# A change to a kernel

A Trainium2 kernel in raw Bass. Each change is traced through the code before it is run; then its result is given, and at the end why.

## The inputs

The reference program's inputs, by name, type and shape:

~~~text
L0_attn_embeddings: float32 [8, 512, 128]
L0_attn_Wq: float32 [16, 128, 8]
L0_attn_bq: float32 [16, 8]
L0_attn_Wk: float32 [16, 128, 8]
L0_attn_bk: float32 [16, 8]
L0_attn_Wv: float32 [16, 128, 8]
L0_attn_bv: float32 [16, 8]
L0_attn_Wo: float32 [128, 128]
L0_attn_bo: float32 [128]
L0_ffn_gate_w: float32 [8, 128]
L0_ffn_gate_b: float32 [8]
L0_ffn_w1: float32 [8, 128, 176]
L0_ffn_b1: float32 [8, 176]
L0_ffn_w3: float32 [8, 128, 176]
L0_ffn_b3: float32 [8, 176]
L0_ffn_w2: float32 [8, 176, 128]
L0_ffn_b2: float32 [8, 128]
L0_ffn_sw1: float32 [128, 176]
L0_ffn_sb1: float32 [176]
L0_ffn_sw3: float32 [128, 176]
L0_ffn_sb3: float32 [176]
L0_ffn_sw2: float32 [176, 128]
L0_ffn_sb2: float32 [128]
L0_c: float32 [8, 128]
L0_wmod: float32 [128, 768]
L1_attn_W_qkv: float32 [128, 384]
L1_attn_b_qkv: float32 [384]
L1_attn_W_proj: float32 [128, 128]
L1_attn_b_proj: float32 [128]
L1_ffn_W_fc: float32 [512, 128]
L1_ffn_W_proj: float32 [128, 512]
L1_c: float32 [8, 128]
L1_wmod: float32 [128, 768]
~~~

## The kernel

This version passes the check below. Parts that the changes do not touch are left out, as marked.

~~~python
from contextlib import ExitStack
import concourse.bass as bass
from concourse import mybir
F32 = mybir.dt.float32
F32R = mybir.dt.float32r
BF16 = mybir.dt.bfloat16
U32 = mybir.dt.uint32
ALU = mybir.AluOpType
ACT = mybir.ActivationFunctionType
AX = mybir.AxisListType
P = 128
NBATCH, SEQ, D = 8, 512, 128
HEADS, DK = 16, 8
TILES = SEQ // P
GROUP = 4
GROUPS = HEADS // GROUP
# ... lines 17 to 26 left out
CH_SA, CH_CA, CH_GA, CH_SB, CH_CB, CH_GB = range(6)
Q_PARTS = (0, 0, 1, 1, 0, 2)
K_PARTS = (0, 1, 0, 1, 2, 0)
ROWS_H = 64
# ... lines 31 to 33 left out
DENS = 1
VW = 32
def offsets(*widths):
    at, where = 0, {}
    for name, width in widths:
# ... lines 39 to 49 left out
def semaphores(nc, ctx, phase, names):
    return {n: ctx.enter_context(nc.semaphore(f"{phase}_{n}")) for n in names.split()}
def wait_apart(s, eng, sem, value):
    eng.wait_ge(sem, value)
    if not isinstance(value, int):
        eng.sem_inc(s["apart"], 1)
def setup_phase(nc, dram, sb):
    x, ident = sb["x"], sb["ident"]
    with ExitStack() as ctx:
        def tile(name, shape, dt=F32):
            return ctx.enter_context(nc.sbuf_tensor(name, shape, dt))
        cT = tile("cT", [P, 2, NBATCH])
        half = tile("c_tanh", [P, 2, NBATCH])
        sil2 = tile("c_silu2", [P, 2, NBATCH])
        sil = tile("c_silu", [P, 2, NBATCH])
        wmod = tile("wmod", [P, 2, 6 * D])
        gsign = tile("gate_sign", [NBATCH, 4 * P])
# ... lines 67 to 73 stand in the diff
        @block.sync
        def _(sp):
            sp.dma_start(cT[:], dram["c"]).then_inc(s["c"], 16)
# ... lines 77 to 141 stand in the diff
            v.scalar_tensor_tensor(gabs[:], gsign[:], -1.0, src, ALU.add, ALU.mult).then_inc(s["chain"], 1)
            v.wait_ge(s["chain"], 3)
            v.tensor_scalar(gmax[:], gabs[:], GATE_MIN, None, ALU.max).then_inc(s["chain"], 1)
# ... lines 145 to 167 stand in the diff
        sp.wait_ge(s["ctx"], b)
    sp.dma_start(sb["den"][:], sb["Oev"][DENS::VW, :, :]).then_inc(s["compact"], 16)
    sp.dma_start(sb["ctxN"][:], sb["Oev"][0::VW // DK, :, :]).then_inc(s["gath"], 16)
def finish_recip(v, sb, s, b):
    v.wait_ge(s["compact"], 16 * (b + 1))
# ... lines 173 to 175 left out
def finish_spread(sp, sb, s, b):
# ... lines 177 to 181 left out
    for i in range(GROUP):
        sp.dma_start(sb["denB"][DK * GROUPS * i:DK * GROUPS * (i + 1), :],
                     sb["rdram"][GROUPS * i:GROUPS * (i + 1), :].unsqueeze(0).to_broadcast([DK, GROUPS, SEQ]))\
          .then_inc(s["dden"], 16)
def finish_context(v, sb, s, b):
    v.wait_ge(s["gath"], 16 * (b + 1))
    v.wait_ge(s["dden"], 16 * GROUP * (b + 1))
    v.tensor_tensor(sb["ctxT"][:], sb["ctxN"][:], sb["denB"][:], ALU.mult).then_inc(s["ctx"], 1)
def finish_weights(p, sb, s, layer, b):
# ... lines 191 to 193 left out
    p.tensor_tensor(sb["wog"][:], sb[f"wo{layer}"], gate[:, b, :], ALU.mult).then_inc(s["wog"], 1)
    p.tensor_tensor(sb["brow"][:], sb["bop"][:, layer, :], gate[0:1, b, :], ALU.mult).then_inc(s["wog"], 1)
def finish_project(pe, sb, s, b, bank):
    pe.wait_ge(s["ctx"], b + 1)
# ... lines 198 to 203 left out
def finish_add(v, sb, s, b, bank):
    xb = sb["x"][:, b * SEQ:(b + 1) * SEQ]
    v.tensor_tensor(xb, xb, bank, ALU.add).then_inc(s["xup"], 1)
def front_stats(v, sb, s, n):
    if n > 0:
        v.wait_ge(s["norm"], n)
    for t in range(TILES):
        last = v.bn_stats(sb["st"][:, t, :], sb["x"][:, n * SEQ + t * P:n * SEQ + (t + 1) * P])
    last.then_inc(s["veps"], 1)
def front_aggregate(v, sb, s, n):
    v.wait_ge(s["veps"], 3 * n + 1)
    for t in range(TILES):
        last = v.bn_aggr(sb["mv"][:, t, :], sb["st"][:, t, :])
    last.then_inc(s["veps"], 1)
    v.wait_ge(s["veps"], 3 * n + 2)
    v.tensor_scalar(sb["nmean"][:], sb["mv"][:, :, 0], -1.0, None, ALU.mult)
    v.tensor_scalar(sb["ve"][:], sb["mv"][:, :, 1], EPS, None, ALU.add).then_inc(s["veps"], 1)
def front_powers(p, sb, s, n):
    p.wait_ge(s["veps"], 3 * n + 3)
    p.tensor_tensor(sb["rstd"][:], sb["ve"][:], sb["mhalf"][:], ALU.pow).then_inc(s["rstd"], 1)
# ... lines 224 to 226 left out
        last = p.tensor_scalar(sb["xn"][:, t, :], sb["x"][:, n * SEQ + t * P:n * SEQ + (t + 1) * P],
                               sb["nmean"][:, t:t + 1], sb["rstd"][:, t:t + 1], ALU.add, ALU.mult)
    last.then_inc(s["norm"], 1)
def front_transpose(pe, sb, s, n, out):
    pe.wait_ge(s["norm"], n + 1)
    for t in range(TILES):
        last = pe.transpose(out[:, t * P:(t + 1) * P], sb["xn"][:, t, :], sb["ident"][:])
    last.then_inc(s["s_fill"], 1)
def front_project(pe, sb, s, layer, which, out):
    w, hT = sb[f"wqkv{layer}"], sb["hT"]
    if which == "v":
        for t in range(TILES):
            last = pe.matmul(out[:, t * P:(t + 1) * P], hT[:, t * P:(t + 1) * P], w[:, 2 * D:3 * D],
                             start=True, stop=True)
    else:
        last = pe.matmul(out, w[:, 0:D] if which == "q" else w[:, D:2 * D], hT[:], start=True, stop=True)
    last.then_inc(s["s_fill"], 1)
def front_hT(nc, sb, s, layer, n, src):
    nc.scalar.activation(sb["hT"][:], src, ACT.Identity, bias=sb["mods"][:, layer, 0, n:n + 1],
                         scale=sb["mods"][:, layer, 1, n:n + 1]).then_inc(s["s_read"], 1)
def front_qk(nc, sb, s, layer, which, src):
    i = "qk".index(which)
    bias = sb[f"bqk{layer}"][:, i:i + 1]
    nc.scalar.activation(sb["parts"][f"{which}0"][:], src, ACT.Identity, bias=bias)
    nc.scalar.activation(sb["full"][which][:], src, ACT.Identity, bias=bias).then_inc(s["s_read"], 1)
def front_v(nc, sb, s, n, src):
    nc.scalar.activation(sb["VP"][:, n % 2, :, :, 0::VW // DK], src.rearrange("p (t h d) -> p t h d", t=TILES, h=HEADS),
                         ACT.Copy).then_inc(s["s_read"], 1)
def front_split(p, sb, s, which, n):
    full, parts = sb["full"][which], sb["parts"]
    k = 2 * n + (1 if which == "q" else 2)
    p.tensor_tensor(full[:], full[:], parts[f"{which}0"][:], ALU.subtract).then_inc(s["r"], 1)
    p.wait_ge(s["r"], k)
    p.tensor_scalar(parts[f"{which}1"][:], full[:], 1.0, 0.0, ALU.mult, ALU.add).then_inc(s["p1"], 1)
    p.wait_ge(s["p1"], k)
    p.tensor_tensor(parts[f"{which}2"][:], full[:], parts[f"{which}1"][:], ALU.subtract).then_inc(s["p2"], 1)
def front_rows(sp, dram, sb, layer, half, sem):
    for r in range(2):
        sp.dma_start(sb["QP"][6 + r::DK, half], dram[f"spareq{layer}"][r]).then_inc(sem, 16)
        sp.dma_start(sb["KP"][6 + r::DK, half], dram[f"sparek{layer}"][r]).then_inc(sem, 16)
def front_stack(sp, sb, s, which, n, read):
    k = 2 * n + (1 + which)
    for part in range(3):
        if part == 0:
            sp.wait_ge(s["s_read"], read)
        elif part == 1:
            sp.wait_ge(s["p1"], k)
        else:
            sp.wait_ge(s["p2"], k)
        for r in range(6):
            if (Q_PARTS, K_PARTS)[which][r] == part:
                sp.dma_start(sb["QK"[which] + "P"][r::DK, n % 2, :, :], sb["parts"]["qk"[which] + str(part)][:])\
                  .then_inc(s["stacked" + "qk"[which]], 16)
def attention_phase(nc, dram, sb, layer):
    causal = layer == 0
    ph = f"at{layer}"
    VP, Oev = sb["VP"], sb["Oev"]
    QP, KP, idb = sb["QP"], sb["KP"], sb["idb"]
    with ExitStack() as ctx:
        def tile(name, shape, dt=F32):
            return ctx.enter_context(nc.sbuf_tensor(f"{ph}_{name}", shape, dt))
# ... lines 288 to 301 left out
        def bank(name, n=1):
            return ctx.enter_context(nc.psum_tensor(f"{ph}_{name}", [P, n, 512], F32))
# ... lines 304 to 307 left out
        mrow = [s[f"rows{g}"] for g in range(GROUPS)]
        block = ctx.enter_context(nc.Block())
        last_b = NBATCH - 1
        ALLG = NBATCH * GROUPS
        BPG = 6 if causal else 8
        LEAD = 11 if causal else 14
        BPB = BPG * GROUPS
        BEATS = BPB * NBATCH
        SHIFT = 0.0 if causal else ALIBI_SHIFT
        LN_AT, Q_AT, K_AT, V_AT, RECIP_AT, CTX_AT, OUT_AT = (
            (14, 17, 20, 6, 9, 17, 19) if causal else (24, 26, 28, 8, 10, 20, 22))
        CHUNKS = ({5: ((0, 0, 256),), 6: ((0, 256, 512),), 7: ((1, 128, 512),), 8: ((3, 384, 512),), 9: ((2, 256, 512),)}
                  if causal else
                  {6: ((0, 0, 256), (0, 256, 512)), 7: ((1, 0, 256),), 8: ((1, 256, 512),), 9: ((2, 0, 256),),
                   10: ((2, 256, 512),), 11: ((3, 0, 256),), 12: ((3, 256, 512),)})
        NCH = sum(len(c) for c in CHUNKS.values())
# ... lines 324 to 329 stand in the diff
        def slots_S(beat):
            if not 0 <= beat < BEATS:
                return []
            G, t = divmod(beat, BPG)
            if causal and t >= 4:
                return [("exp", G, t, t - 4)]
            return [("exp", G, t, 0), ("exp", G, t, 1)]
        def fills(beat):
            out = []
# ... lines 339 to 346 stand in the diff
            return out
        def chunks(beat):
            return [(beat - off) // BPG for off in CHUNKS if (beat - off) % BPG == 0 and 0 <= (beat - off) // BPG < ALLG], \
                   [off for off in CHUNKS if (beat - off) % BPG == 0 and 0 <= (beat - off) // BPG < ALLG]
# ... lines 351 to 357 left out
        for name in (("ln", 0), ("q", 0), ("k", 0), ("v", 0)):
            s_slot[name] = len(s_slot)
        for beat in range(-LEAD, END):
# ... lines 361 to 370 left out
        def _(pe):
            def open_S(name):
                n = s_slot[name]
                if n >= 3:
                    pe.wait_ge(s["s_read"], n - 2)
# ... lines 376 to 381 left out
            def norm_T(n):
                out = open_S(("ln", n))
                front_transpose(pe, sb, s, n, out)
            def project(which, n):
                out = open_S((which, n))
                pe.wait_ge(s["s_read"], s_slot[("ln", n)] + 1)
                front_project(pe, sb, s, layer, which, out)
            def max_T(G):
                out = open_S(("max", G))
                pe.wait_ge(s["nmx"], G + 1)
                pe.transpose(out[0:32, 0:P // 2].bitcast(BF16), nmx[:, G % 2].rearrange("p a c -> p (a c)"),
                             idb[:]).then_inc(s["s_fill"], 1)
            def max_score(G, t):
                b, g = divmod(G, GROUPS)
                out = open_M(("max", G, t))
                if g == 0 and t == 0:
                    if b == 0:
                        pe.wait_ge(s["const"], 64 if not causal else 96)
                    if b == 1:
                        pe.wait_ge(s["const2"], 64)
                    for which in range(2):
                        pe.wait_ge(pk[which], 96 * (b + 1))
                def piece(c, a, qt, at, first):
                    p0, hp = ROWS_H * c, 2 * g + a
                    width = (qt + 1) * P if causal else SEQ
# ... lines 407 to 412 left out
                elif t < 4:
                    qt = 3 - t // 2
                    for c in range(2):
                        rows = slice(ROWS_H * c, ROWS_H * (c + 1))
# ... lines 417 to 420 left out
                else:
                    qt = 5 - t
                    w = (qt + 1) * P
                    for c in range(2):
                        rows = slice(ROWS_H * c, ROWS_H * (c + 1))
# ... lines 426 to 431 left out
            def key_score(G, t, c):
# ... lines 433 to 450 left out
                last.then_inc(s["s_fill"], 1)
# ... lines 452 to 456 left out
            def values(G, off):
                b = G // GROUPS
                for kt, lo, hi in CHUNKS[off]:
                    pe.wait_ge(s["diag"], UNITS * G + UNIT_OF[kt] + 1)
                    if kt == 0 and lo == 0:
                        if G > 0:
                            pe.wait_ge(s["oev"], G)
                        if G % GROUPS == 0:
                            pe.wait_ge(s["s_read"], s_slot[("v", b)] + 1)
# ... lines 466 to 484 left out
            def start_spikes():
                out = open_S(("sln", 0))
                pe.wait_ge(spk["norm"], 1)
                for t in range(TILES):
                    last = pe.transpose(out[:, t * P:(t + 1) * P], sb["xn"][:, t, :], sb["ident"][:])
                last.then_inc(s["s_fill"], 1)
            def start_experts(name):
                out = open_S((name, 0))
                if name == "eln":
                    pe.wait_ge(ex["norm"], 1)
                    for t in range(TILES):
                        last = pe.transpose(out[:, t * P:(t + 1) * P], sb["xn"][:, t, :], sb["ident"][:])
                elif name == "elog":
                    pe.wait_ge(s["s_read"], s_slot[("eln", 0)] + 1)
# ... lines 499 to 501 left out
                else:
                    pe.wait_ge(ex["ch"], ROUTE_STEPS)
                    for t in range(TILES):
                        last = pe.transpose(out[0:ALL_EXP, t * P:(t + 1) * P], sb["route"]["rw"][:, t, :], sb["ident"][:])
                last.then_inc(s["s_fill"], 1)
# ... lines 507 to 516 stand in the diff
                for _, G, t, c in slots_S(beat):
                    key_score(G, t, c)
                for G, off in zip(*chunks(beat)):
                    values(G, off)
                for name in fills(beat):
                    if name[0] == "max":
                        max_T(name[1])
                    elif name[0] == "ln":
                        norm_T(name[1])
                    elif name[0][0] == "e":
                        start_experts(name[0])
                    elif name[0] == "sln":
                        start_spikes()
                    else:
                        project(*name)
# ... lines 532 to 534 left out
        def _(a):
            def filled(name):
                n = s_slot[name]
                a.wait_ge(s["s_fill"], n + 1)
                return Sb[:, n % 3, :]
            def read_hT(n):
                src = filled(("ln", n))
                front_hT(nc, sb, s, layer, n, src)
            def read_qk(which, n):
                src = filled((which, n))
                if n > 0:
                    a.wait_ge(pk["qk".index(which)], 96 * n)
                front_qk(nc, sb, s, layer, which, src)
            def read_v(n):
                src = filled(("v", n))
                if n >= 2:
                    a.wait_ge(s["pv"], NCH * GROUPS * (n - 1))
                front_v(nc, sb, s, n, src)
            def shift_rows(G):
                src = filled(("max", G))
                if G >= 2:
                    a.wait_ge(mrow[(G - 2) % GROUPS], 32 * ((G - 2) // GROUPS + 1))
                nc.scalar.activation(nrow[:, G % 2, :], src[0:32, 0:P // 2].bitcast(BF16), ACT.Copy)\
                  .then_inc(s["s_read"], 1)
            def exp(G, t, c):
# ... lines 560 to 570 left out
                nc.scalar.activation(dst, src, ACT.Exp).then_inc(s["s_read"], 1)
            def start_spikes():
                src = filled(("sln", 0))
                nc.scalar.activation(sb["hT"][:], src, ACT.Identity, bias=sb["mods"][:, 1, 2, 0:1],
                                     scale=sb["mods"][:, 1, 3, 0:1]).then_inc(s["s_read"], 1)
            def start_experts(name):
                src = filled((name, 0))
                if name == "eln":
                    nc.scalar.activation(sb["hT"][:], src, ACT.Identity, bias=sb["mods"][:, 0, 2, 0:1],
                                         scale=sb["mods"][:, 0, 3, 0:1]).then_inc(s["s_read"], 1)
                elif name == "elog":
                    nc.scalar.activation(sb["route"]["raw"][:], src[:, 0:TILES * EXPERTS].rearrange("p (t e) -> p t e", t=TILES),
                                         ACT.Copy).then_inc(s["s_read"], 1)
                else:
                    nc.scalar.activation(sb["rwT0"][:], src[0:ALL_EXP, :], ACT.Copy).then_inc(s["s_read"], 1)
            def read_O(G):
                b, g = divmod(G, GROUPS)
                a.wait_ge(s["pv"], NCH * (G + 1))
                if g == 0 and b > 0:
# ... lines 590 to 600 stand in the diff
                G, off = divmod(beat - OEV_AT, BPG)
                if off == 0 and 0 <= G < ALLG:
                    read_O(G)
                if causal and divmod(beat, BPB) == (4, 12):
# ... lines 605 to 611 left out
                for name in fills(beat):
                    if name[0] == "max":
                        shift_rows(name[1])
                    elif name[0] == "ln":
                        read_hT(name[1])
                    elif name[0] == "v":
                        read_v(name[1])
# ... lines 619 to 625 left out
        def _(v):
            def reduce_max(G, t):
# ... lines 628 to 634 left out
                elif t < 4:
# ... lines 636 to 641 left out
                                    src[:, :, 0:2 * (qt + 1) * P].rearrange("p c (a w) -> p c a w", a=2),
                                    AX.X, ALU.max).then_inc(s["m_read"], 1)
            def add_out(b):
                n = m_slot[("out", b)]
                v.wait_ge(s["m_fill"], n + 1)
# ... lines 647 to 663 stand in the diff
                if causal and (n, at) == (4, 3):
                    v.wait_ge(sb["experts_loaded"], 48)
                    v.tensor_scalar(sb["hi"]["w1"][:], sb["w_raw"]["w1"][:], 1.0, None, ALU.mult).then_inc(ex["hi1"], 1)
                if causal and (n, at) == (4, 15):
                    v.wait_ge(ex["hi1"], 1)
                    v.tensor_tensor(sb["lo"]["w1"][:], sb["w_raw"]["w1"][:], sb["hi"]["w1"][:].bitcast(F32), ALU.subtract)\
                     .then_inc(ex["lo1"], 1)
                if causal and (n, at) == (5, 3):
                    v.wait_ge(ex["hi3"], 1)
                    v.tensor_tensor(sb["lo"]["w3"][:], sb["w_raw"]["w3"][:], sb["hi"]["w3"][:].bitcast(F32), ALU.subtract)
                if causal and (n, at) == (6, 10):
                    expert_stats(v, sb, ex, 0)
                if causal and (n, at) == (6, 14):
                    v.wait_ge(s["s_fill"], s_slot[("ln", last_b)] + 1)
                    expert_normalise(v, sb, ex, 0)
                if causal and (n, at) == (6, 23):
                    v.wait_ge(s["s_read"], s_slot[("elog", 0)] + 1)
# ... lines 681 to 687 left out
                if not causal and (n, at) == (6, 12):
                    v.wait_ge(s["norm"], NBATCH)
                    spike_stats(v, sb, spk, 0)
                if not causal and (n, at) == (6, 16):
                    v.wait_ge(s["s_fill"], s_slot[("ln", last_b)] + 1)
# ... lines 693 to 695 left out
                if not causal and (n, at) == (7, 6):
                    v.wait_ge(s["s_fill"], s_slot[("sln", 0)] + 1)
# ... lines 698 to 703 left out
        def _(p):
            def normalise(n):
                if n > 0:
                    p.wait_ge(s["s_fill"], s_slot[("ln", n - 1)] + 1)
                front_normalise(p, sb, s, n)
            def split(which, n):
                p.wait_ge(s["s_read"], s_slot[(which, n)] + 1)
                front_split(p, sb, s, which, n)
            def shifts(G):
                p.wait_ge(s["m_read"], m_slot[("max", G, BPG - 1)] + 1)
                if G >= 2:
                    p.wait_ge(s["s_fill"], s_slot[("max", G - 2)] + 1)
                top = mx[:, G % 2].rearrange("p c a t -> p (c a t)")
                p.tensor_scalar(nm32[:, G % 2, :], top, -1.0, SHIFT, ALU.mult, ALU.add)
                p.tensor_scalar(nmx[:, G % 2, 0, :], top, -1.0, SHIFT, ALU.mult, ALU.add).then_inc(s["nm0"], 1)
# ... lines 719 to 721 left out
            def decayed(n):
                p.wait_ge(s["s_read"], s_slot[("v", n)] + 1)
                cols = VD[:, n % 2, :, :, 0::VW // DK]
                p.tensor_tensor(cols, VP[:, n % 2, 0:TILES - 1, :, 0::VW // DK],
                                decay[:].unsqueeze(1).unsqueeze(3).to_broadcast([P, TILES - 1, HEADS, DK]),
                                ALU.mult).then_inc(s["vd"], 1)
            def diagonal(G, u):
                if not causal:
                    p.wait_ge(s["s_read"], s_slot[("exp", G, 2 * u + 1, 1)] + 1)
                    g = G % GROUPS
                    blocks = E[:, u, :, u * P:(u + 1) * P]
                    p.tensor_tensor(blocks, blocks, factor[:, GROUP * g:GROUP * (g + 1), :], ALU.mult)\
                     .then_inc(s["diag"], 1)
                    return
                p.wait_ge(s["s_read"], s_slot[("exp", G, 2 * u + 1, 1)] + 1)
                if u == 0:
                    diags = (E0[:, G % 2, :, 0:P],)
                elif u == 1:
                    diags = (E13[:, G % 2, :, 0:P], E13[:, G % 2, :, SEQ - P:SEQ])
                else:
                    diags = (E2[:, G % 2].rearrange("p c (a q) -> p (c a) q", a=2)[:, :, 0:P],)
                for blocks in diags:
# ... lines 744 to 755 stand in the diff
                for half in range(2):
                    p.tensor_scalar(VD[:, half, :, :, DENS], decay[:].unsqueeze(1).to_broadcast([P, TILES - 1, HEADS]),
                                    1.0, 0.0, ALU.mult, ALU.add)
                decayed(0)
            for beat in range(-LEAD, END + 2):
                if beat >= 2 and (beat - 2) % 2 == 0:
                    G, t = divmod(beat - 2, BPG)
                    if G < ALLG:
                        diagonal(G, t // 2)
                n, at = divmod(beat, BPB)
# ... lines 766 to 778 stand in the diff
                if causal and (n, at) == (6, 12):
                    expert_powers(p, sb, ex, 0)
                if causal and (n, at) == (6, 18):
                    p.wait_ge(s["s_read"], s_slot[("eln", 0)] + 1)
                    expert_split(p, sb, ex, 0, sb["h_hi0"][:], sb["h_lo0"][:])
                if not causal and at == V_AT + 1 and 1 <= n + 1 <= last_b:
                    decayed(n + 1)
                if at == OUT_AT + 3 and 0 <= n <= last_b:
                    if n == 0 and causal:
                        p.wait_ge(sb["gates_ready"], 16)
                    finish_weights(p, sb, s, layer, n)
        @block.sync
        def _(sp):
            def stack(n, which):
                if n >= 2:
                    sp.wait_ge(s["s_fill"], done_S(n - 2))
                front_stack(sp, sb, s, which, n, s_slot[("qk"[which], n)] + 1)
            def send_rows(G):
                b, g = divmod(G, GROUPS)
                sp.wait_ge(s["s_read"], s_slot[("max", G)] + 1)
                for part in range(2):
# ... lines 800 to 824 stand in the diff
                    for name in ("wfc", "wproj"):
                        sp.dma_start(sb[name][:], dram[name]).then_inc(spk["load"], 16)
                if b == last_b - 1 and causal:
                    sp.wait_ge(ex["lo1"], 1)
                    sp.dma_start(sb["w_raw"]["w1"][:], dram["sel"]).then_inc(ex["sel"], 16)
                if b > 0:
                    finish_gather(sp, sb, s, b - 1)
                send_rows(GROUPS * b + 2)
                if b > 0:
                    finish_spread(sp, sb, s, b - 1)
                send_rows(GROUPS * b + 3)
                if b < last_b:
                    send_rows(GROUPS * b + 4)
def expert_stats(v, sb, s, bn):
    r = sb["route"]
    for t in range(TILES):
        last = v.bn_stats(r["st"][:, t, :], sb["x"][:, bn * SEQ + t * P:bn * SEQ + (t + 1) * P])
# ... lines 842 to 844 left out
        last = v.bn_aggr(r["mv"][:, t, :], r["st"][:, t, :])
    last.then_inc(s["stats"], 1)
    v.wait_ge(s["stats"], 2 * bn + 2)
    v.tensor_scalar(r["ve"][:], r["mv"][:, :, 1], EPS, None, ALU.add).then_inc(s["veps"], 1)
def expert_powers(p, sb, s, bn):
    p.wait_ge(s["veps"], bn + 1)
    p.tensor_tensor(sb["route"]["rstd"][:], sb["route"]["ve"][:], sb["mhalf"][:], ALU.pow).then_inc(s["rstd"], 1)
# ... lines 852 to 854 left out
        last = v.tensor_scalar(sb["xn"][:, t, :], sb["x"][:, bn * SEQ + t * P:bn * SEQ + (t + 1) * P],
                               sb["route"]["mv"][:, t, 0:1], sb["route"]["rstd"][:, t:t + 1], ALU.subtract, ALU.mult)
    last.then_inc(s["norm"], 1)
def expert_split(p, sb, s, bn, h_hi, h_lo):
    p.tensor_scalar(h_hi, sb["hT"][:], 1.0, 0.0, ALU.mult, ALU.add).then_inc(s["hhi"], 1)
    p.wait_ge(s["hhi"], bn + 1)
    p.tensor_tensor(h_lo, sb["hT"][:], h_hi.bitcast(F32), ALU.subtract).then_inc(s["hlo"], 1)
def route_step(v, s, bn, k, ins):
    ins.then_inc(s["ch"], 1)
    v.wait_ge(s["ch"], ROUTE_STEPS * bn + k)
# ... lines 865 to 870 left out
def route_exp(nc, a, sb, s, bn):
    a.wait_ge(s["ch"], ROUTE_STEPS * bn + 2)
# ... lines 873 to 883 left out
        last = v.max(r["m8"][:, t, :], r["bi"][:, t, :])
    route_step(v, s, bn, 7, last)
    for t in range(TILES):
        last = v.max_index(r["i8"][:, t, :], r["m8"][:, t, :], r["bi"][:, t, :])
# ... lines 888 to 894 left out
    route_step(v, s, bn, 10, v.tensor_tensor(r["k1"][:], numbers, chosen(0), ALU.is_equal))
    route_step(v, s, bn, 11, v.tensor_tensor(r["k2"][:], numbers, chosen(1), ALU.is_equal))
# ... lines 897 to 899 left out
def expert_phase(nc, dram, sb):
    x, ident, gate, mods = sb["x"], sb["ident"], sb["gateB0"], sb["mods"]
    gate_w, b1, b3 = (sb[n] for n in ("gate_w", "b1", "b3"))
    R_ROWS = R_LOW + ALL_EXP
    with ExitStack() as ctx:
        def tile(name, shape, dt=F32):
            return ctx.enter_context(nc.sbuf_tensor(f"ex_{name}", shape, dt))
# ... lines 907 to 917 left out
        def bank(name, n=1):
            return ctx.enter_context(nc.psum_tensor(f"ex_{name}", [P, n, 512], F32))
        Ab, Bb, Rb, Yb, Tb = bank("Ab", 2), bank("Bb", 2), bank("Rb", 2), bank("Yb"), bank("Tb")
        s = sb["ex"]
        at = sb["attention"]
# ... lines 923 to 925 left out
        last_b = NBATCH - 1
# ... lines 927 to 941 left out
        def _(p):
            def split(bn, half):
                if bn >= 2:
                    p.wait_ge(s["up"], N * bn - N)
                p.wait_ge(s["hT"], bn + 1)
                expert_split(p, sb, s, bn, h_hi[half][:], h_lo[half][:])
            def update_x(b):
                xb = x[:, bass.ds(b * SEQ, SEQ)]
                wait_apart(s, p, s["t1"], b + 1)
                p.tensor_tensor(xb, xb, t1[:], ALU.add).then_inc(s["xup"], 1)
            def body(b, half):
# ... lines 953 to 961 left out
                if b == last_b:
                    front_powers(p, sb, nx, 1)
                    p.wait_ge(nx["s_fill"], 1)
                    front_normalise(p, sb, nx, 1)
                    for i, which in enumerate("qk"):
                        p.wait_ge(nx["s_read"], 2 + i)
                        front_split(p, sb, nx, which, 0)
            p.memset(rwr[:].bitcast(F32), 0.0).then_inc(s["zero"], 1)
# ... lines 970 to 972 left out
        def _(a):
            def read_hT(bn):
                a.wait_ge(s["fill"], 3 * bn + (LN + 1))
                if not is_int(bn, 0):
                    a.wait_ge(s["hlo"], bn)
                nc.scalar.activation(hT[:], Tb[:, 0, :], ACT.Identity, bias=mods[:, 0, 2, bass.ds(bn, 1)],
                                     scale=mods[:, 0, 3, bass.ds(bn, 1)]).then_inc(s["hT"], 1)
                a.wait_ge(s["hT"], bn + 1)
                a.sem_inc(s["free"], 1)
# ... lines 982 to 1106 left out
        def _(pe):
            def norm_T(bn):
                if not is_int(bn, 0):
                    pe.wait_ge(s["free"], 3 * bn + LN)
                pe.wait_ge(s["norm"], bn + 1)
                for t in range(TILES):
                    last = pe.transpose(Tb[:, 0, t * P:(t + 1) * P], xn[:, t, :], ident[:])
                last.then_inc(s["fill"], 1)
# ... lines 1115 to 1193 left out
        last = v.bn_stats(sb["st"][:, t, :], sb["x"][:, bn * SEQ + t * P:bn * SEQ + (t + 1) * P])
# ... lines 1195 to 1197 left out
        last = v.bn_aggr(sb["mv"][:, t, :], sb["st"][:, t, :])
# ... lines 1199 to 1207 left out
        last = v.tensor_scalar(sb["xn"][:, t, :], sb["x"][:, bn * SEQ + t * P:bn * SEQ + (t + 1) * P],
                               sb["mv"][:, t, 0:1], sb["rstd"][:, t:t + 1], ALU.subtract, ALU.mult)
    last.then_inc(s["norm"], 1)
def spike_phase(nc, dram, sb, out):
    x, ident, gate, mods = (sb[n] for n in ("x", "ident", "gateB1", "mods"))
    wfc, wproj, xn = sb["wfc"], sb["wproj"], sb["xn"]
    FT = FFN // P
    last_b = NBATCH - 1
    with ExitStack() as ctx:
        def tile(name, shape, dt=F32):
            return ctx.enter_context(nc.sbuf_tensor(f"sp_{name}", shape, dt))
# ... lines 1219 to 1223 left out
        def bank(name, n=1):
            return ctx.enter_context(nc.psum_tensor(f"sp_{name}", [P, n, 512], F32))
# ... lines 1226 to 1228 left out
        at = sb["attention"]
        block = ctx.enter_context(nc.Block())
        @block.gpsimd
        def _(p):
            def gated(b):
# ... lines 1234 to 1241 left out
                p.tensor_tensor(xb, xb, t1[:], ALU.add).then_inc(s["xup"], 1)
            p.tensor_scalar(gate, gate, 1.0 / STEPS, 0.0, ALU.mult, ALU.add).then_inc(s["gate"], 1)
# ... lines 1244 to 1250 left out
        def _(sp):
            finish_gather(sp, sb, at, last_b)
            finish_spread(sp, sb, at, last_b)
            for b in range(NBATCH):
                sp.wait_ge(s["xup"], b + 1)
                sp.dma_start(out[b].rearrange("(t p) d -> p t d", p=P),
                             x[:, b * SEQ:(b + 1) * SEQ].rearrange("p (t d) -> p t d", t=TILES))\
                  .then_inc(sb["stored"], 16)
            sp.wait_ge(sb["stored"], 16 * NBATCH)
        @block.tensor
        def _(pe):
            def norm_T(bn):
                if bn >= 2:
                    pe.wait_ge(s["hT"], bn)
                pe.wait_ge(s["norm"], bn + 1)
                for t in range(TILES):
                    last = pe.transpose(Tb[:, 0, t * P:(t + 1) * P], xn[:, t, :], ident[:])
                last.then_inc(s["fill"], 1)
# ... lines 1269 to 1282 left out
            pe.wait_ge(s["load"], 32)
# ... lines 1284 to 1295 left out
        def _(a):
            def read_hT(bn):
                a.wait_ge(s["fill"], bn + 1)
                if bn >= 2:
                    a.wait_ge(s["up"], FT * (bn - 1))
                nc.scalar.activation(hT[bn % 2][:], Tb[:, 0, :], ACT.Identity, bias=mods[:, 1, 2, bn:bn + 1],
                                     scale=mods[:, 1, 3, bn:bn + 1]).then_inc(s["hT"], 1)
# ... lines 1303 to 1321 left out
        def _(v):
            def level(b, k):
# ... lines 1324 to 1329 left out
                else:
                    v.wait_ge(s["lvl"], STEPS * b + k)
                    v.scalar_tensor_tensor(out, src, levels[k], out, ALU.is_gt, ALU.add).then_inc(s["lvl"], 1)
            for b in range(NBATCH + 1):
# ... lines 1334 to 1342 left out
                if b == 2:
                    v.wait_ge(s["proj"], 1)
                    finish_add(v, sb, at, last_b, Pb[:, 0, :])
                    v.wait_ge(at["xup"], NBATCH)
# ... lines 1347 to 1349 left out
def build(nc, dram, out):
    with ExitStack() as ctx:
        sb = {}
# ... lines 1353 to 1355 left out
        tile("ident", [P, P])
        tile("mhalf", [P, TILES])
        tile("mods", [P, 2, 4, NBATCH])
# ... lines 1359 to 1364 left out
        tile("VP", [P, 2, TILES, HEADS, VW])
        tile("wog", [P, P])
        tile("brow", [1, P])
        tile("bop", [1, 2, P])
# ... lines 1369 to 1379 left out
        sb["parts"] = {n: ctx.enter_context(nc.sbuf_tensor(n, [P, SEQ], BF16)) for n in ("q0", "q1", "q2", "k0", "k1", "k2")}
        sb["full"] = {n: ctx.enter_context(nc.sbuf_tensor(f"full_{n}", [P, SEQ], F32)) for n in "qk"}
        sb["at"] = [semaphores(
            nc, ctx, f"at{layer}", "const const2 table veps rstd norm s_fill s_read m_fill m_read stackedq stackedk "
            "rows0 rows1 rows2 rows3 r p1 p2 nm0 nmx diag vd vdz pv oev compact gath rden rdram dden ctx wog xup")
            for layer in range(2)]
        tile("ones", [1, P])
        sb["gates_dram"] = nc.dram_tensor("gates_dram", (NBATCH, 4 * P), F32, kind="Internal").ap()
        sb["rdram"] = nc.dram_tensor("rdram", (HEADS, SEQ), F32, kind="Internal").ap()
        sb["keep"] = ctx
        tile("gate_rows", [NBATCH, 4 * P])
        tile("gates", [P, NBATCH, 4 * P])
        tile("columns", [P, COLUMNS["end"]])
        tile("rows", [P, ROWS["end"]])
        tile("b2", [ALL_EXP, D])
        for layer in range(2):
            for i, n in enumerate("AB"):
                k = 2 * layer + i
                sb[f"gate{n}{layer}"] = sb["gates"][:, :, k * P:(k + 1) * P]
        for whole, parts in (("columns", COLUMNS), ("rows", ROWS)):
# ... lines 1400 to 1406 stand in the diff
        with ExitStack() as expert_ctx:
            def expert_tile(name, shape, dt=F32):
                return expert_ctx.enter_context(nc.sbuf_tensor(f"ex_{name}", shape, dt))
            sb["ex"] = semaphores(nc, expert_ctx, "ex", "loaded sel zero hi1 lo1 hi3 stats veps rstd norm fill free hT hhi "
                                  "hlo proj ch exp rwT rhi rlo up u3 z th hh down y t1 xup")
# ... lines 1412 to 1414 left out
            sb["w2"] = expert_tile("w2", [P, HTILES, D])
# ... lines 1416 to 1419 left out
            sb["route"] = {n: expert_tile(n, [P, TILES] + shape, dt) for n, shape, dt in (
# ... lines 1421 to 1423 left out
                ("k1", [EXPERTS], F32), ("k2", [EXPERTS], F32), ("k12", [EXPERTS], F32), ("rw", [ALL_EXP], F32))}
# ... lines 1425 to 1465 left out
    for layer in range(2):
# ... lines 1467 to 1527 left out
    for whole, parts in (("columns", COLUMNS), ("rows", ROWS)):
# ... lines 1529 to 1532 left out
def kernel(**inputs):
# ... lines 1534 to 1538 left out
    dram = {n: nc.dram_tensor(f"in_{n}", a.shape, mybir.dt.from_np(a.dtype), kind="ExternalInput").ap()
# ... lines 1540 to 1544 left out
~~~

## The check

Each version is built for the chip and then run in the instruction-level simulator with its race detector on. The run must end, and the outputs must be finite and agree with the reference within bounds. A version can fail by a data race, a semaphore race, a deadlock, NaN or inf, wrong values, a read of memory that it has not written, or a refusal by the build. The simulator fills memory that was never written with NaN and refuses most reads of bytes that still belong to an earlier tile.

## Change 1, to the kernel above

~~~diff
--- before.py
+++ after.py
@@ -67,7 +67,8 @@
         gabs = tile("gate_abs", [NBATCH, 4 * P])
         gmax = tile("gate_max", [NBATCH, 4 * P])
         ps = ctx.enter_context(nc.psum_tensor("setup_ps", [P, 3, 512], F32))
-        s = semaphores(nc, ctx, "su", "c x0 wmod load zero ident tanh sil mm chain")
+        fb = ctx.enter_context(nc.psum_tensor("setup_front", [P, 4, 512], F32))
+        s = semaphores(nc, ctx, "su", "c x0 wmod columns load zero ident tanh sil mm mods scaled chain vp")
         front = sb["at"][0]
         s["apart"] = sb["apart"]
         block = ctx.enter_context(nc.Block())
@@ -77,65 +78,102 @@
             sp.dma_start(x[:, 0:SEQ].rearrange("p (t d) -> p t d", t=TILES),
                          dram["x"][0].rearrange("(t p) d -> p t d", p=P)).then_inc(s["x0"], 16)
             sp.dma_start(wmod[:], dram["wmod"]).then_inc(s["wmod"], 16)
-            sp.dma_start(sb["columns"][:], dram["columns"]).then_inc(s["load"], 16)
-            sp.dma_start(sb["rows"][:], dram["rows"].partition_broadcast(P)).then_inc(s["load"], 16)
-            sp.dma_start(sb["b2"][:], dram["b2"]).then_inc(s["load"], 16)
-            sp.dma_start(x[:, SEQ:].rearrange("p (m d) -> p m d", d=D),
-                         dram["x"][1:].rearrange("b (t p) d -> p (b t) d", p=P)).then_inc(sb["x_rest"], 16)
+            sp.dma_start(sb["columns"][:], dram["columns"]).then_inc(s["columns"], 16)
             front_rows(sp, dram, sb, 0, 0, front["const"])
             for name in ("maskq", "maskk"):
                 sp.dma_start(sb[name][:], dram[name]).then_inc(front["const"], 16)
-            sp.wait_ge(s["load"], 48)
+            sp.dma_start(x[:, SEQ:2 * SEQ].rearrange("p (t d) -> p t d", t=TILES),
+                         dram["x"][1].rearrange("(t p) d -> p t d", p=P)).then_inc(sb["x1"], 16)
+            sp.dma_start(sb["rows"][:], dram["rows"].partition_broadcast(P)).then_inc(s["load"], 16)
+            sp.dma_start(sb["b2"][:], dram["b2"]).then_inc(s["load"], 16)
+            front_stack(sp, sb, front, 0, 0, 2)
             sp.wait_ge(s["chain"], 5)
             sp.dma_start(sb["gates_dram"], sb["gate_rows"][:]).then_inc(sb["gates_sent"], 16)
+            sp.wait_ge(s["load"], 32)
         @block.gpsimd
         def _(g):
             g.memset(ident[:], 0.0).then_inc(s["zero"], 1)
             g.memset(sb["mhalf"][:], -0.5)
-            g.memset(sb["ones"][:], 1.0)
-            g.memset(sb["VP"][:], 0.0).then_inc(s["zero"], 1)
             g.wait_ge(s["zero"], 1)
             g.affine_select(out=ident[:], in_=ident[:], compare_op=ALU.not_equal, fill=1.0, base=0,
                             pattern=[[-1, P]], channel_multiplier=1).then_inc(s["ident"], 1)
-            g.wait_ge(s["zero"], 2)
-            g.memset(sb["VP"][:, :, :, :, DENS:DENS + 1], 1.0)
+            g.memset(sb["ones"][:], 1.0)
+            g.memset(sb["VP"][:], 0.0).then_inc(s["zero"], 1)
             front_powers(g, sb, front, 0)
             front_normalise(g, sb, front, 0)
+            g.wait_ge(s["zero"], 2)
+            g.memset(sb["VP"][:, :, :, :, DENS:DENS + 1], 1.0).then_inc(s["vp"], 1)
+            g.wait_ge(front["s_read"], 2)
+            front_split(g, sb, front, "q", 0)
         @block.scalar
         def _(a):
             a.wait_ge(s["c"], 16)
             nc.scalar.activation(half[:], cT[:], ACT.Tanh, scale=0.5).then_inc(s["tanh"], 1)
+            a.wait_ge(s["mods"], 1)
+            a.wait_ge(front["s_fill"], 1)
+            front_hT(nc, sb, front, 0, 0, fb[:, 0, :])
+            a.wait_ge(s["scaled"], 1)
+            for i, which in enumerate("qk"):
+                a.wait_ge(front["s_fill"], 2 + i)
+                front_qk(nc, sb, front, 0, which, fb[:, 1 + i, :])
+            a.wait_ge(s["vp"], 1)
+            a.wait_ge(front["s_fill"], 4)
+            front_v(nc, sb, front, 0, fb[:, 3, :])
+            front_stack(a, sb, front, 1, 0, 3)
         @block.tensor
         def _(t):
+            def modulation(layer, i):
+                ch = (CH_SA, CH_CA, CH_SB, CH_CB)[i]
+                k = layer * 4 + i
+                return t.matmul(ps[:, 1, k * NBATCH:(k + 1) * NBATCH], wmod[:, layer, ch * D:(ch + 1) * D],
+                                sil[:, layer, :], start=True, stop=True)
             t.wait_ge(s["sil"], 1)
             t.wait_ge(s["wmod"], 16)
+            modulation(0, 0)
+            modulation(0, 1).then_inc(s["mm"], 1)
             for layer in range(2):
                 for i, ch in enumerate((CH_GA, CH_GB)):
                     k = 2 * layer + i
                     last = t.matmul(ps[0:NBATCH, 0, k * P:(k + 1) * P], sil[:, layer, :],
                                     wmod[:, layer, ch * D:(ch + 1) * D], start=True, stop=True)
             last.then_inc(s["mm"], 1)
-            for layer in range(2):
-                for i, ch in enumerate((CH_SA, CH_CA, CH_SB, CH_CB)):
-                    k = layer * 4 + i
-                    last = t.matmul(ps[:, 1, k * NBATCH:(k + 1) * NBATCH], wmod[:, layer, ch * D:(ch + 1) * D],
-                                    sil[:, layer, :], start=True, stop=True)
+            t.wait_ge(s["ident"], 1)
+            front_transpose(t, sb, front, 0, fb[:, 0, :])
+            t.wait_ge(s["scaled"], 1)
+            t.wait_ge(front["s_read"], 1)
+            for i, which in enumerate("qkv"):
+                front_project(t, sb, front, 0, which, fb[:, 1 + i, :])
+            for layer, i in ((0, 2), (0, 3), (1, 0), (1, 1), (1, 2), (1, 3)):
+                last = modulation(layer, i)
             last.then_inc(s["mm"], 1)
-            t.wait_ge(s["load"], 48)
             for layer in range(2):
                 last = t.matmul(ps[0:1, 2, layer * P:(layer + 1) * P], sb[f"bv{layer}"], sb[f"wo{layer}"],
                                 start=True, stop=True)
             last.then_inc(s["mm"], 1)
         @block.vector
         def _(v):
-            v.wait_ge(s["x0"], 16)
-            front_stats(v, sb, front, 0)
-            front_aggregate(v, sb, front, 0)
+            def modulated(layer, i):
+                k = layer * 4 + i
+                return v.tensor_scalar(sb["mods"][:, layer, i, :], ps[:, 1, k * NBATCH:(k + 1) * NBATCH],
+                                       float(i % 2), None, ALU.add)
+            def scale(layer):
+                for name, width in (("wqkv", D), ("bqk", 1)):
+                    w = sb[f"{name}{layer}"][:, 0:width]
+                    last = v.tensor_scalar(w, w, float(DK) ** -0.5, None, ALU.mult)
+                return last
             v.wait_ge(s["tanh"], 1)
             v.scalar_tensor_tensor(sil2[:], half[:], 1.0, cT[:], ALU.add, ALU.mult).then_inc(s["chain"], 1)
             v.wait_ge(s["chain"], 1)
             v.tensor_scalar(sil[:], sil2[:], 0.5, None, ALU.mult).then_inc(s["sil"], 1)
+            v.wait_ge(s["x0"], 16)
+            front_stats(v, sb, front, 0)
+            front_aggregate(v, sb, front, 0)
             v.wait_ge(s["mm"], 1)
+            modulated(0, 0)
+            modulated(0, 1).then_inc(s["mods"], 1)
+            v.wait_ge(s["columns"], 16)
+            scale(0).then_inc(s["scaled"], 1)
+            v.wait_ge(s["mm"], 2)
             src = ps[0:NBATCH, 0, :]
             v.tensor_scalar(gsign[:], src, 0.0, 2.0, ALU.is_ge, ALU.mult).then_inc(s["chain"], 1)
             v.wait_ge(s["chain"], 2)
@@ -145,23 +183,27 @@
             v.wait_ge(s["chain"], 4)
             v.scalar_tensor_tensor(sb["gate_rows"][:], gsign[:], -1.0, gmax[:], ALU.add, ALU.mult)\
              .then_inc(s["chain"], 1)
-            v.wait_ge(s["mm"], 2)
-            for layer in range(2):
-                for i in range(4):
-                    k = layer * 4 + i
-                    v.tensor_scalar(sb["mods"][:, layer, i, :], ps[:, 1, k * NBATCH:(k + 1) * NBATCH],
-                                    float(i % 2), None, ALU.add)
             v.wait_ge(s["ident"], 1)
             v.tensor_copy(sb["idb"][:], ident[:])
-            v.wait_ge(s["load"], 48)
+            scale(1)
+            full, parts = sb["full"]["k"], sb["parts"]
+            v.wait_ge(front["s_read"], 3)
+            v.wait_ge(front["r"], 1)
+            v.tensor_tensor(full[:], full[:], parts["k0"][:], ALU.subtract).then_inc(front["r"], 1)
+            v.wait_ge(front["r"], 2)
+            v.wait_ge(front["p1"], 1)
+            v.tensor_copy(parts["k1"][:], full[:]).then_inc(front["p1"], 1)
+            v.wait_ge(front["p1"], 2)
+            v.wait_ge(front["p2"], 1)
+            v.tensor_tensor(parts["k2"][:], full[:], parts["k1"][:], ALU.subtract).then_inc(front["p2"], 1)
+            v.wait_ge(s["mm"], 3)
+            for layer, i in ((0, 2), (0, 3), (1, 0), (1, 1), (1, 2), (1, 3)):
+                modulated(layer, i)
+            v.wait_ge(s["mm"], 4)
+            v.wait_ge(s["load"], 32)
             for layer in range(2):
-                for name, width in (("wqkv", D), ("bqk", 1)):
-                    w = sb[f"{name}{layer}"][:, 0:width]
-                    v.tensor_scalar(w, w, float(DK) ** -0.5, None, ALU.mult)
-            v.wait_ge(s["mm"], 3)
-            for layer in range(2):
-                v.tensor_tensor(sb["bop"][:, layer, :], ps[0:1, 2, layer * P:(layer + 1) * P], sb[f"bo{layer}"][0:1, :],
-                                ALU.add)
+                last = v.tensor_tensor(sb["bop"][:, layer, :], ps[0:1, 2, layer * P:(layer + 1) * P],
+                                       sb[f"bo{layer}"][0:1, :], ALU.add)
 def finish_gather(sp, sb, s, b):
     sp.wait_ge(s["oev"], GROUPS * (b + 1))
     if b > 0:
@@ -324,6 +366,8 @@
         OEV_AT = max(CHUNKS)
         END = BEATS + OEV_AT - BPG + 1
         NEXT_FILLS = {(6, 16): "eln", (6, 20): "elog", (7, 10): "erw"} if causal else {(6, 20): "sln"}
+        EARLY = {-2: "ln", 1: "q", 4: "k"} if causal else {}
+        FIRST = 2 if causal else 1
         UNITS = 3 if causal else 4
         UNIT_OF = {0: 0, 1: 1, 3: 1, 2: 2} if causal else {0: 0, 1: 1, 2: 2, 3: 3}
         CH_DONE = (2, 4, 5) if causal else (2, 4, 6, 8)
@@ -339,8 +383,10 @@
             if (beat + 4) % BPG == 0 and 0 <= (beat + 4) // BPG < ALLG:
                 out.append(("max", (beat + 4) // BPG))
             n, at = divmod(beat, BPB)
+            if beat in EARLY:
+                out.append((EARLY[beat], 1))
             for name, when, lead in (("ln", LN_AT, 2), ("q", Q_AT, 2), ("k", K_AT, 2), ("v", V_AT, 1)):
-                if at == when and 1 <= n + lead <= last_b:
+                if at == when and (FIRST if lead == 2 else 1) <= n + lead <= last_b:
                     out.append((name, n + lead))
             if (n, at) in NEXT_FILLS:
                 out.append((NEXT_FILLS[(n, at)], 0))
@@ -507,10 +553,6 @@
             def out_proj(b):
                 out = open_M(("out", b))
                 finish_project(pe, sb, s, b, out[:, 0, :]).then_inc(s["m_fill"], 1)
-            if causal:
-                norm_T(0)
-                for which in "qkv":
-                    project(which, 0)
             for beat in range(-LEAD, END):
                 if m_of(beat) is not None:
                     max_score(*m_of(beat))
@@ -590,11 +632,6 @@
                     a.wait_ge(s["gath"], 16 * b)
                     a.wait_ge(s["compact"], 16 * b)
                 nc.scalar.activation(Oev[:, g, :], Ob[:, 0, :], ACT.Copy).then_inc(s["oev"], 1)
-            if causal:
-                read_hT(0)
-                read_qk("q", 0)
-                read_qk("k", 0)
-                read_v(0)
             for beat in range(-LEAD, END):
                 for _, G, t, c in slots_S(beat):
                     exp(G, t, c)
@@ -647,17 +684,19 @@
                 finish_add(v, sb, s, b, Mb[:, 2 * (n % 2), :])
                 v.wait_ge(s["xup"], b + 1)
                 v.sem_inc(s["m_read"], 1)
-            if causal:
-                v.wait_ge(sb["x_rest"], 16)
-                front_stats(v, sb, s, 1)
-                front_aggregate(v, sb, s, 1)
             for beat in range(-LEAD, END):
                 if m_of(beat) is not None:
                     reduce_max(*m_of(beat))
                 if out_of(beat) is not None:
                     add_out(out_of(beat))
                 n, at = divmod(beat, BPB)
+                if causal and beat == -8:
+                    v.wait_ge(sb["x1"], 16)
+                    front_stats(v, sb, s, 1)
+                    front_aggregate(v, sb, s, 1)
                 if at == LN_AT - 7 and 2 <= n + 2 <= last_b:
+                    if causal and n == 0:
+                        v.wait_ge(sb["x_rest"], 16)
                     front_stats(v, sb, s, n + 2)
                 if at == LN_AT - 6 and 2 <= n + 2 <= last_b:
                     front_aggregate(v, sb, s, n + 2)
@@ -744,12 +783,7 @@
                     last = p.affine_select(out=blocks, in_=blocks, compare_op=ALU.is_ge, fill=0.0, base=0,
                                            pattern=[[0, GROUP], [1, P]], channel_multiplier=-1)
                 last.then_inc(s["diag"], 1)
-            if causal:
-                split("q", 0)
-                split("k", 0)
-                front_powers(p, sb, s, 1)
-                normalise(1)
-            else:
+            if not causal:
                 p.memset(VD[:], 0.0).then_inc(s["vdz"], 1)
                 p.wait_ge(s["table"], 32)
                 p.wait_ge(s["vdz"], 1)
@@ -766,13 +800,18 @@
                 G, off = divmod(beat + LEAD - BPG, BPG)
                 if off == 0 and 0 <= G < ALLG:
                     shifts(G)
+                if causal and beat == -7:
+                    front_powers(p, sb, s, 1)
+                    normalise(1)
+                if causal and beat in EARLY and beat > 0:
+                    split(EARLY[beat], 1)
                 if at == LN_AT - 4 and 2 <= n + 2 <= last_b:
                     front_powers(p, sb, s, n + 2)
                 if at == LN_AT - 3 and 2 <= n + 2 <= last_b:
                     normalise(n + 2)
-                if at == Q_AT + 1 and 1 <= n + 2 <= last_b:
+                if at == Q_AT + 1 and FIRST <= n + 2 <= last_b:
                     split("q", n + 2)
-                if at == K_AT + 1 and 1 <= n + 2 <= last_b:
+                if at == K_AT + 1 and FIRST <= n + 2 <= last_b:
                     split("k", n + 2)
                 if not causal and (n, at) in ((6, 13), (7, 3)):
                     spike_powers(p, sb, spk, n - 6)
@@ -800,25 +839,30 @@
                     sp.dma_start(QP[R_SHIFT + part::ROWS_H, b % 2, 2 * g:2 * g + 2, :],
                                  nrow[16 * part:16 * part + 16, G % 2, :]).then_inc(mrow[g], 16)
             if causal:
-                stack(0, 0)
-                stack(0, 1)
                 front_rows(sp, dram, sb, layer, 1, s["const2"])
             else:
                 sp.dma_start(decay[:], dram["decay"]).then_inc(s["table"], 16)
                 sp.dma_start(factor[:], dram["alibi"]).then_inc(s["table"], 16)
+            send_rows(0)
             if causal:
-                sp.wait_ge(sb["gates_sent"], 16)
-                sp.dma_start(sb["gates"][:], sb["gates_dram"].partition_broadcast(P)).then_inc(sb["gates_ready"], 16)
-            send_rows(0)
+                sp.dma_start(sb["x"][:, 2 * SEQ:].rearrange("p (m d) -> p m d", d=D),
+                             dram["x"][2:].rearrange("b (t p) d -> p (b t) d", p=P)).then_inc(sb["x_rest"], 16)
             for b in range(NBATCH):
-                if b < last_b:
-                    if b == 0:
-                        sp.wait_ge(s["const2"], 64)
+                if b == 0:
+                    sp.wait_ge(s["const2"], 64)
+                if b == 0 and causal:
+                    send_rows(1)
+                    stack(1, 0)
+                    stack(1, 1)
+                elif b < last_b:
                     stack(b + 1, 0)
-                send_rows(GROUPS * b + 1)
-                if b < last_b:
+                    send_rows(GROUPS * b + 1)
                     stack(b + 1, 1)
+                else:
+                    send_rows(GROUPS * b + 1)
                 if b == 0 and causal:
+                    sp.wait_ge(sb["gates_sent"], 16)
+                    sp.dma_start(sb["gates"][:], sb["gates_dram"].partition_broadcast(P)).then_inc(sb["gates_ready"], 16)
                     for dst, src in ((sb["w_raw"]["w1"], "w1"), (sb["w_raw"]["w3"], "w3"), (sb["w2"], "w2")):
                         sp.dma_start(dst[:], dram[src]).then_inc(sb["experts_loaded"], 16)
                 if b == 0 and not causal:
@@ -1400,7 +1444,7 @@
             names = list(parts)
             for n, after in zip(names, names[1:]):
                 sb[n] = sb[whole][:, parts[n]:parts[after]]
-        for n in ("x_rest", "gates_sent", "gates_ready", "stored", "apart"):
+        for n in ("x1", "x_rest", "gates_sent", "gates_ready", "stored", "apart"):
             sb[n] = ctx.enter_context(nc.semaphore(n))
         sb["sp"] = semaphores(nc, ctx, "sp", "load stats veps rstd norm fill hT up relu sq down lvl gate proj t1 xup")
         setup_phase(nc, dram, sb)
~~~

### Trace

1. The diff, hunk by hunk.
 - Setup semaphores: adds `setup_front` (4 PSUM banks beside `setup_ps`'s 3) and the semaphores `columns mods scaled vp`.
 - Setup SP: `columns` gets its own semaphore, x batch 1 goes to `x1`, the q stack is issued here, `load` counts 32.
 - Setup Pool: `ones` and `VP` memsets move behind `affine_select`; `front_powers` and `front_normalise` move ahead of `wait_ge(s["zero"], 2)`; `vp` and the q split are added.
 - Setup ACT: hT, q, k, v of batch 0 from `fb`, then the k stack.
 - Setup PE: modulations are split, `mm` counts 4, front transpose and projections are added, the `load` wait goes.
 - Setup DVE: modulated/scale helpers, k split of batch 0, reordered waits.
 - Attention: `EARLY` and `FIRST`, prologues removed on PE, ACT, DVE, Pool; SP order changed, x_rest issued there.
 - Build: semaphore `x1`.

2. Space. PSUM in setup is 3 + 4 = 7 banks of 8 where `ps` and `fb` are the open tensors. The new semaphores number five. No new SBUF tile appears.

3. Setup PE and PSUM banks. `modulation(0, 0)`, `modulation(0, 1)` write bank 1 of `ps`, `mm`=1; gates write bank 0, `mm`=2. DVE reads bank 1 after `mm`>=1. Could PE write bank 1 again during that read? The six later modulations follow `t.wait_ge(s["scaled"], 1)`, and DVE increments `scaled` after both `modulated` calls on its FIFO queue. Closed. DVE rereads bank 1 after `mm`>=3, while PE is in bank 2. In `fb`, transpose uses bank 0 and q, k, v use banks 1, 2, 3, each read after `s_fill` 1 to 4. All these matmuls are single `start=True, stop=True`, so cleared bits lose no sum.

4. PE's removed `load` wait: `bv`, `wo` are the operands. A contraction over partitions and the per-partition bias use fit the columns tensor; PE has passed `scaled`, which DVE raises only after `columns`>=16. The `COLUMNS` table itself is left out. `bo{layer}[0:1, :]` is read after `load`>=32.

5. Progress in setup. DVE: tanh, sil, x0, stats (`veps` 1, 2, 3), `mm`>=1, `mods`, `columns`, `scaled`. Pool: `veps`>=3, rstd, norm. PE: norm>=1, `s_fill`=1. ACT: hT, `s_read`=1; PE projects; ACT reads q (`s_read`=2), k (3), waits `vp`, reads v (4). Pool raises `vp` before its `s_read`>=2 wait, and the wait is for q, which ACT reads before needing `vp`. DVE reaches `s_read`>=3 with all inputs issued. SP's q stack waits 2, `p1`>=1, `p2`>=1; ACT's k stack waits 3, `p1`>=2, `p2`>=2. No cycle.

6. Shared counters `r`, `p1`, `p2`. DVE waits `r`>=1 before adding its own increment, `p1`>=1 likewise, `p2`>=1 likewise. Pool's waits use k=1. Each value is therefore met by one increment. In attention, q of batch 1 has k=3 and k of batch 1 has k=4: the counts continue. `stackedk` moves from ACT's queue to SP's, but `read_qk` waits `pk`>=96 for n=1 and SP's first stack waits its `s_read`, so the increments are ordered.

7. Setup Pool, first trip, in program order:
 - `g.memset(ident[:], 0.0)`, `zero`=1
 - `g.memset(sb["mhalf"][:], -0.5)`, no increment
 - `g.wait_ge(s["zero"], 1)`
 - `affine_select`, increments `ident`
 - memset `ones`; memset `VP`, `zero`=2
 - `front_powers`: `p.wait_ge(s["veps"], 3)`, then `tensor_tensor(rstd, ve, mhalf, ALU.pow)`
 - `front_normalise`
 - `g.wait_ge(s["zero"], 2)`

 What tells the `pow` that `mhalf` has landed? The wait for `zero`>=1 covers only the ident memset, issued before `mhalf`. The wait for `zero`>=2 would cover it, since that increment belongs to a later Pool instruction, but it now stands behind the `pow`. Before the change it stood in front.

8. Can another path close that? `veps`=3 comes from DVE after `tanh` (ACT), `x0` (DMA), `chain` and its own stats. None of these waits on Pool; DVE's `ident` wait comes much later. So no semaphore chain runs from the `mhalf` memset to its read.

9. Is program order enough on Pool? The Trainium skill's GPSIMD page says completion of a Pool instruction gates only those that wait on its semaphore and does not hold back the next Pool instruction. It gives the stale-read danger for partitions of a different core; here memset and `pow` are elementwise over the same partitions, so silicon is likely to return -0.5. The kernel nevertheless waits for same-engine, same-partition dependencies: ident memset before `affine_select`, VP memset before its DENS column, `r` and `p1` inside `front_split`. A detector that accepts only semaphore order reports the `mhalf` pair. One that lets in-order distance count would not, since three Pool instructions lie between.

10. VP. DENS memset waits `zero`>=2, `vp` follows, ACT's `front_v` waits `vp`, and PE reaches VP through `s_read`. Closed.

11. Attention early beats, LEAD=11. DVE at beat -8 waits `x1`, stats 1; Pool at -7 waits `veps`>=6 and `s_fill`>=1; PE fills ln 1 at -2, q 1 at 1, k 1 at 4, v 1 at 6 (`V_AT`, n=0). Lead-2 fills start at batch 2, beat 14. Pool splits at 1 and 4 after those fills, and `shifts(1)` at beat 1 comes first. No earlier fill of batch 1 remains, since `FIRST`=2.

12. SP in attention: send_rows(0) (max at beat -4), x_rest, send_rows(1) (beat 2), stacks of batch 1 (beats 1 and 4), gates, weights, send_rows(2) (beat 8). DVE needs x_rest at beat 7, issued by then. `gates_ready` is needed at (0, 22). The last batch takes the `else` arm and sends rows without a stack, as required. x columns from 2*SEQ have no reader before the x_rest wait.

13. Weighing. Banks, counters, early fills and SP order hold. One access is unordered: Pool's `pow` reads `mhalf` with no wait behind its memset, because `wait_ge(s["zero"], 2)` moved past it. It is met in the setup block. The values would probably be right, so the forecast is a report by the race detector, with real doubt as to whether it credits Pool's queue order.

Verdict before the run: it fails with a data race (chance of passing: 36 in 100).

### Result

The version failed with a data race.

~~~text
RaceCondition: Single-core race (core 0)
READ(mhalf) without proper synchronization with prior op WRITE(mhalf) which is Pool instruction #6, but this READ is only synchronized with Pool instructions through #5.
Prior Instruction I-80 :  PL Memset out=[dt.float32@mhalf_set:[[4, 128], [1, 4]]] mode=Const constant=3204448256 
Current Instruction I-88 :  PL TensorTensor wait:S[at0_veps]>=3 out=[dt.float32@rstd_set:[[4, 128], [1, 4]]] in=[dt.float32@ve_set:[[4, 128], [1, 4]], dt.float32@mhalf_set:[[4, 128], [1, 4]]] op=AluOpType.pow  update:S[at0_rstd]++1
~~~

## Trying a fix

Steps 7 and 13 found it: I-80 is Pool #6, the `mhalf` memset, and I-88 is the `pow`. `wait_ge(s["zero"], 1)` covers Pool only through #5, the `ident` memset. The repair puts `mhalf` under that wait, so its memset goes before `ident`'s.

~~~diff
--- before.py
+++ after.py
@@ -93,6 +93,6 @@
         @block.gpsimd
         def _(g):
+            g.memset(sb["mhalf"][:], -0.5)
             g.memset(ident[:], 0.0).then_inc(s["zero"], 1)
-            g.memset(sb["mhalf"][:], -0.5)
             g.wait_ge(s["zero"], 1)
             g.affine_select(out=ident[:], in_=ident[:], compare_op=ALU.not_equal, fill=1.0, base=0,
~~~

With `mhalf` first, the increment that makes `zero` 1 belongs to a later Pool instruction, so the wait before `affine_select` also covers `mhalf` ahead of the `pow`. No count, wait or byte of space changes. The remaining risk is a second fault in the new setup or early beats, which the first stop hid. The shared counters `r`, `p1`, `p2` and the stack semaphores look ordered, so a pass is likely. Chance of passing: 84 in 100.

The patched version passed the check.

The pass confirms that the swap cures the race: the existing wait for `zero`>=1 now covers the `mhalf` memset (the patched version was not run on a chip). No wait or increment is added, and the change's later `VP` wait stays. The patch gives up only the early place of the `ident` memset, now queued behind `mhalf`. Moving `g.wait_ge(s["zero"], 2)` back ahead of `front_powers` would also order the pair, but behind the `VP` memset.

## Why change 1 failed

The deciding rule, which the message shows, is that Pool program order alone is no synchronization for the checker: with no drain between, a read is covered only through the Pool instruction whose increment was waited for.

Before the change, `g.wait_ge(s["zero"], 2)` stood ahead of `front_powers`. Its increment came from the `VP` memset, issued after `mhalf`.

On a chip, both operands cover 128 partitions from the same start, so each core reads what it wrote itself. The GPSIMD page's stale read concerns a different core, so harm is unlikely (not run).

The trace in hindsight. The forecast was right. Steps 7 and 8 decided it and hold.

Step 13 is loosely worded in "with no wait behind its memset": waits for `zero`>=1 and `veps`>=3 both stand between, but neither covers the memset.

Step 9's doubt is settled: the three Pool instructions between the pair earned no credit from the checker. Step 4 rested on the left-out `COLUMNS` table; the patched version's pass shows no fault there in the simulator. No second fault showed.

To carry over. When a wait is moved later on Pool, list every earlier Pool instruction that the wait covered, whether by its own increment or through a later instruction's, and check that each dependent access now ahead of the wait still has a covering wait.
